# Fewer dense tiles in the first GCN layer: a new layer-0 unit schedule, filler slots and pacing of units against the adjacency build

A Trainium2 kernel in raw Bass, reviewed for correctness before it was run.

## The reference

~~~python
import numpy as np
import jax
import jax.numpy as jnp
def _softmax(x, axis=-1):
    return jax.nn.softmax(x, axis=axis)
def _gelu(x):
    return jax.nn.gelu(x, approximate=True)
def _silu(x):
    return jax.nn.silu(x)
def _sigmoid(x):
    return jax.nn.sigmoid(x)
def _layernorm(x, axis=-1, eps=1e-05):
    m = jnp.mean(x, axis=axis, keepdims=True)
    v = jnp.var(x, axis=axis, keepdims=True)
    return (x - m) / jnp.sqrt(v + eps)
def _scatter_add(tgt, idx, src, axis=0):
    return tgt.at[idx].add(src)
def _segment_sum(src, seg, n):
    return jax.ops.segment_sum(src, seg, n)
kernel_name = 'mk_gnn_ffn_d1_gnn_r8_d2da37'
def setup_inputs(seed: int=0):
    np.random.seed(seed)
    _w = jnp.asarray
    def _rec_inputs():
        import jax
        import jax.numpy as jnp
        _gk = jax.random.key(seed)
        x = -0.0003713 + 1 * jax.random.normal(jax.random.fold_in(_gk, 1), (6250, 256), jnp.float32)
        src = jax.random.randint(jax.random.fold_in(_gk, 2), (200000,), 0, 6250, jnp.int32)
        dst = jnp.minimum((6250 * jax.random.uniform(jax.random.fold_in(_gk, 3), (200000,)) ** 2.0).astype(jnp.int32), 49999)
        _o = jnp.argsort(dst, stable=True)
        src = src[_o]
        dst = dst[_o]
        return (x, src, dst)
    x, src, dst = _rec_inputs()
    def _L0_gnn_setup():
        import jax, jax.numpy as jnp
        import numpy as np
        N_NODES = 6250
        def _gcn_norm(edge_index, num_nodes):
            src, dst = (edge_index[0], edge_index[1])
            loop = jnp.arange(num_nodes, dtype=src.dtype)
            src = jnp.concatenate([src, loop])
            dst = jnp.concatenate([dst, loop])
            deg = jax.ops.segment_sum(jnp.ones_like(dst, dtype=jnp.float32), dst, num_segments=num_nodes)
            dinv = jax.lax.rsqrt(deg)
            norm = dinv[src] * dinv[dst]
            return (src, dst, norm)
        def _gcn_conv(x, W, b, src, dst, norm, num_nodes):
            h = x @ W
            msg = h[src] * norm[:, None]
            agg = jax.ops.segment_sum(msg, dst, num_segments=num_nodes)
            return agg + b
        key = jax.random.key(seed)
        ks = jax.random.split(key, 8)
        in_dim, hidden_dim, out_dim = (256, 256, 256)
        x = jax.random.normal(ks[0], (N_NODES, in_dim), dtype=jnp.float32)
        edge_index = jax.random.randint(ks[1], (2, 200000), 0, N_NODES, dtype=jnp.int32)
        def glorot(k, fan_in, fan_out):
            s = jnp.sqrt(6.0 / (fan_in + fan_out)).astype(jnp.float32)
            return jax.random.uniform(k, (fan_in, fan_out), jnp.float32, -s, s)
        return {'x': x, 'W1': glorot(ks[2], in_dim, hidden_dim), 'b1': jnp.zeros((hidden_dim,), jnp.float32), 'W2': glorot(ks[3], hidden_dim, hidden_dim), 'b2': jnp.zeros((hidden_dim,), jnp.float32), 'W3': glorot(ks[4], hidden_dim, out_dim), 'b3': jnp.zeros((out_dim,), jnp.float32), 'edge_index': edge_index}
    _L0_gnn_all = _L0_gnn_setup()
    _L0_gnn_in = {k: v for k, v in _L0_gnn_all.items() if k in ('W1', 'b1', 'W2', 'b2', 'W3', 'b3')}
    del _L0_gnn_all
    def _L0_ffn_setup():
        import jax, jax.numpy as jnp
        import numpy as np
        B, S, D = (8, 512, 256)
        H = 4 * D
        CAPACITY = 0.5
        key = jax.random.key(seed)
        ks = jax.random.split(key, 6)
        x = jax.random.normal(ks[0], (B, S, D), dtype=jnp.float32)
        attention_mask = jnp.zeros((B, 1, 1, S), dtype=jnp.float32)
        wr = jax.random.normal(ks[1], (D, 1), dtype=jnp.float32) * 0.02
        br = jnp.zeros((1,), dtype=jnp.float32)
        w1 = jax.random.normal(ks[2], (D, H), dtype=jnp.float32) * 0.02
        b1 = jnp.zeros((H,), dtype=jnp.float32)
        w2 = jax.random.normal(ks[3], (H, D), dtype=jnp.float32) * 0.02
        b2 = jnp.zeros((D,), dtype=jnp.float32)
        return {'x': x, 'attention_mask': attention_mask, 'wr': wr, 'br': br, 'w1': w1, 'b1': b1, 'w2': w2, 'b2': b2}
    _L0_ffn_all = _L0_ffn_setup()
    _L0_ffn_in = {k: v for k, v in _L0_ffn_all.items() if k in ('attention_mask', 'wr', 'br', 'w1', 'b1', 'w2', 'b2')}
    del _L0_ffn_all
    return {'x': x, 'src': src, 'dst': dst, 'L0_gnn_W1': _L0_gnn_in['W1'], 'L0_gnn_b1': _L0_gnn_in['b1'], 'L0_gnn_W2': _L0_gnn_in['W2'], 'L0_gnn_b2': _L0_gnn_in['b2'], 'L0_gnn_W3': _L0_gnn_in['W3'], 'L0_gnn_b3': _L0_gnn_in['b3'], 'L0_ffn_attention_mask': _L0_ffn_in['attention_mask'], 'L0_ffn_wr': _L0_ffn_in['wr'], 'L0_ffn_br': _L0_ffn_in['br'], 'L0_ffn_w1': _L0_ffn_in['w1'], 'L0_ffn_b1': _L0_ffn_in['b1'], 'L0_ffn_w2': _L0_ffn_in['w2'], 'L0_ffn_b2': _L0_ffn_in['b2']}
def reference(x, src, dst, L0_gnn_W1, L0_gnn_b1, L0_gnn_W2, L0_gnn_b2, L0_gnn_W3, L0_gnn_b3, L0_ffn_attention_mask, L0_ffn_wr, L0_ffn_br, L0_ffn_w1, L0_ffn_b1, L0_ffn_w2, L0_ffn_b2):
    import jax
    import jax.numpy as jnp
    def _L0_gnn_ref(x, W1, b1, W2, b2, W3, b3, edge_index):
        import jax, jax.numpy as jnp
        import numpy as np
        N_NODES = 6250
        def _gcn_norm(edge_index, num_nodes):
            src, dst = (edge_index[0], edge_index[1])
            loop = jnp.arange(num_nodes, dtype=src.dtype)
            src = jnp.concatenate([src, loop])
            dst = jnp.concatenate([dst, loop])
            deg = jax.ops.segment_sum(jnp.ones_like(dst, dtype=jnp.float32), dst, num_segments=num_nodes)
            dinv = jax.lax.rsqrt(deg)
            norm = dinv[src] * dinv[dst]
            return (src, dst, norm)
        def _gcn_conv(x, W, b, src, dst, norm, num_nodes):
            h = x @ W
            msg = h[src] * norm[:, None]
            agg = jax.ops.segment_sum(msg, dst, num_segments=num_nodes)
            return agg + b
        num_nodes = x.shape[0]
        src, dst, norm = _gcn_norm(edge_index, num_nodes)
        h = jax.nn.relu(_gcn_conv(x, W1, b1, src, dst, norm, num_nodes))
        h = jax.nn.relu(_gcn_conv(h, W2, b2, src, dst, norm, num_nodes))
        return _gcn_conv(h, W3, b3, src, dst, norm, num_nodes)
    def _L0_ffn_ref(x, attention_mask, wr, br, w1, b1, w2, b2):
        import jax, jax.numpy as jnp
        import numpy as np
        B, S, D = (8, 512, 256)
        H = 4 * D
        CAPACITY = 0.5
        b, s, d = x.shape
        weights = (jnp.einsum('bsd,do->bso', x, wr) + br)[..., 0]
        k = max(1, int(CAPACITY * s))
        kk = k - 1 if k > 1 else 1
        _, idx = jax.lax.top_k(weights, k)
        sel_idx = idx[:, :kk]
        sel = jnp.take_along_axis(x, sel_idx[:, :, None], axis=1)
        h = jax.nn.gelu(jnp.einsum('bkd,dh->bkh', sel, w1) + b1)
        y = jnp.einsum('bkh,hd->bkd', h, w2) + b2
        w_sel = jnp.take_along_axis(weights, sel_idx, axis=1)
        y = y * w_sel[..., None]
        batch_idx = jnp.arange(b)[:, None]
        processed = jnp.zeros_like(x).at[batch_idx, sel_idx].set(y)
        return processed + x
    edge_index = jnp.stack([src, dst])
    x = x + _L0_gnn_ref(_layernorm(x, axis=-1), L0_gnn_W1, L0_gnn_b1, L0_gnn_W2, L0_gnn_b2, L0_gnn_W3, L0_gnn_b3, edge_index)
    x = x + _L0_ffn_ref(_layernorm(x, axis=-1)[None], L0_ffn_attention_mask, L0_ffn_wr, L0_ffn_br, L0_ffn_w1, L0_ffn_b1, L0_ffn_w2, L0_ffn_b2)[0]
    return x
_drawn_inputs = setup_inputs
def setup_inputs(seed=0):
    import zlib
    import numpy as np
    out = dict(_drawn_inputs(seed))
    spreads = {'L0_gnn_b1': (0.0, 0.288),
     'L0_gnn_b2': (0.0, 0.1),
     'L0_gnn_b3': (0.0, 0.1),
     'L0_ffn_b1': (0.0, 0.8),
     'L0_ffn_b2': (0.0, 0.733)}
    factors = {'L0_gnn_W1': 7.881, 'L0_ffn_wr': 3.912, 'L0_ffn_w1': 4.614, 'L0_ffn_w2': 4.286}
    for name, (base, spread) in spreads.items():
        noise = np.random.default_rng([zlib.crc32(name.encode()), seed]).standard_normal(out[name].shape)
        drawn = base * np.exp(spread * noise) if base else spread * noise
        out[name] = jnp.asarray(drawn.astype(out[name].dtype))
    for name, factor in factors.items():
        out[name] = (out[name] * factor).astype(out[name].dtype)
    return out
~~~

## The kernel before

This version passed the check below.

Parts that the change does not touch are left out, as marked.

~~~python
from contextlib import ExitStack
import math
import numpy as np
import concourse.bass as bass
from concourse import mybir
ALU = mybir.AluOpType
ACT = mybir.ActivationFunctionType
AX = mybir.AxisListType
F32 = mybir.dt.float32
F16 = mybir.dt.float16
I32 = mybir.dt.int32
RED = bass.bass_isa.ReduceOp
P = 128
D = 256
HALVES = D // P
N = 6250
TILES = -(-N // P)
NP = TILES * P
LAST = N - (TILES - 1) * P
E = 200000
EJ = 13
ET = P * EJ
ETILES = -(-E // P)
PAD = 8191
MARGIN = 3.9
DENSE = (32, 32, 34)
TD, GATHERED = max(DENSE), min(DENSE)
TWICE = TD - GATHERED
TS = TILES - GATHERED
W = 4
WC = W * TILES
def quota(base, width):
    reach = [math.sqrt(min(d, N) / N) for d in (base, base + width)]
    n = E * (reach[1] - reach[0])
    return max(1, math.ceil((n + MARGIN * math.sqrt(n)) / P))
def steps_of(t, w):
    return sum(quota(P * t + i, w) for i in range(0, P, w))
WIDTH_OF = [min((4, 3), key=lambda w: steps_of(t, w) * (400 + TILES * w)) for t in range(TD)]
BASE = [P * t + i for t in range(TD) for i in range(0, P, WIDTH_OF[t])]
WIDTH = [min(WIDTH_OF[t], P - i) for t in range(TD) for i in range(0, P, WIDTH_OF[t])]
QUOTA = [quota(P * t + i, WIDTH_OF[t]) for t in range(TD) for i in range(0, P, WIDTH_OF[t])]
DWIN = len(BASE)
SPARSE0 = DWIN + 1
BASE += [TD * P] + [P * (GATHERED + i) for i in range(TS)]
WIDTH += [0] + [P] * TS
QUOTA += [0] + [quota(P * (GATHERED + i), P) for i in range(TS)]
WN = len(BASE)
WCOLS = -(-WN // P)
WNS = WCOLS * P
DSTEPS = sum(QUOTA[:SPARSE0])
CHD = -(-DSTEPS // P)
SSTEPS = sum(QUOTA[SPARSE0:])
CHS = -(-SSTEPS // P)
CH = CHD + CHS
SBASE = CHD * P
FIRST = [sum(QUOTA[:w]) if w < SPARSE0 else SBASE + sum(QUOTA[SPARSE0:w]) for w in range(WNS + 1)]
SFIRST = [sum(QUOTA[SPARSE0:SPARSE0 + i]) for i in range(TS + 1)]
WINDOW_OF = {FIRST[w] + i: w for w in range(WN) for i in range(QUOTA[w])}
TILE_WINDOW = [BASE.index(P * t) for t in range(TD)] + [DWIN]
DENSE_SETS = sorted(set(DENSE))
IDLE_WINDOWS = [(TILE_WINDOW[d] if d < TD else DWIN, SPARSE0 + d - GATHERED) for d in DENSE_SETS]
def runs_of(first, last, same):
    out, a = [], first
    for w in range(first, last):
        if w + 1 == last or not same(w):
            out.append((a, w + 1))
            a = w + 1
    return out
BASE_RUNS = runs_of(0, TD, lambda t: WIDTH_OF[t + 1] == WIDTH_OF[t])
STEP_RUNS = runs_of(0, WN, lambda w: QUOTA[w + 1] == QUOTA[w] and w + 1 != SPARSE0)
PICKS = [(k, max(a, k * P), min(b, k * P + P)) for k in range(WCOLS) for a, b in STEP_RUNS
         if QUOTA[a] and max(a, k * P) < min(b, k * P + P)]
PICK_AT = [P * (k + 1) + FIRST[k * P] for k in range(WCOLS)]
PICK_SIZE = P * (WCOLS + 1) + SBASE + SSTEPS
SPANS = [(c, k) for c in range(CH) for k in range(WCOLS)
         if any(WINDOW_OF.get(s, -1) // P == k for s in range(c * P, c * P + P))]
TILE_SPANS = [(c, t) for c in range(CHD) for t in range(TD)
              if any(WINDOW_OF[s] in range(TILE_WINDOW[t], TILE_WINDOW[t + 1]) for s in range(c * P, min(c * P + P, DSTEPS)))]
BATCHES = [[0]] + [list(range(c, min(c + 2, CHD))) for c in range(1, CHD, 2)] + [
    list(range(c, min(c + 2, CH))) for c in range(CHD, CH, 2)]
BATCH_AT = [0, 6] + [32 + 4 * b for b in range(len(BATCHES) - 2)]
FIRST_CHUNKS = 3
assert all(k == 0 for c, k in SPANS if c < FIRST_CHUNKS)
PER_BANK = {4: 2, 3: 3}
def groups_of():
    out = []
    for t in range(TD):
        per = 2 * PER_BANK[WIDTH_OF[t]]
        for w in range(TILE_WINDOW[t], TILE_WINDOW[t + 1], per):
            out.append((t, w, min(w + per, TILE_WINDOW[t + 1])))
    return out
EGROUPS = groups_of()
GROUP_OF = {w: v for v, (t, a, b) in enumerate(EGROUPS) for w in range(a, b)}
NPAIR = -(-DSTEPS // 2)
RING = 8
EVACS = len(EGROUPS)
PER_TILE = EVACS // TD
ASLOTS = 3
GR = 16
HOTS = 24
LAG = 5
AHEAD = 8
KC = 7
GROUPS = TILES // KC
HID = 4 * D
HM = HID // P
KEEP = max(1, int(0.5 * N)) - 1
EPS = 1e-5
BN = 6
NORMS = (7, 7, 7, 7, 7, 7, 5, 2)
NORM_FROM = [sum(NORMS[:g]) for g in range(len(NORMS) + 1)]
SLOTS = -(-KEEP // P)
LAST_SLOT = KEEP - (SLOTS - 1) * P
BLOCK = 4
BLOCKS = [range(0, 1)] + [range(c, min(c + BLOCK, SLOTS)) for c in range(1, SLOTS, BLOCK)]
BLOCK_OF = {s: (c, s - b[0]) for c, b in enumerate(BLOCKS) for s in b}
ROUNDS = [(27, 15), (23, 15), (19, 15), (15, 15), (11, 15), (7, 15), (3, 15), (0, 7)]
SPARSE_FROM = (4 * TILES + 4, 300, 300)
SPARSE_TO = [n * TILES - 30 for n in DENSE]
PAUSE = (9, 5, 5)
def steps_gathered(t):
    return QUOTA[SPARSE0 + t - GATHERED]
def merged(layer):
    dense = [(t, i) for t in range(DENSE[layer]) for i in range(TILES)]
    sparse = []
    for t in range(DENSE[layer], TILES):
        sparse += [(t, i) for i in range(1 + steps_gathered(t))] + [None] * PAUSE[layer]
    sparse, n, out = sparse[:-PAUSE[layer]], 0, []
    for d, u in enumerate(dense):
        out.append(u)
        while n < len(sparse) and (d + 1 - SPARSE_FROM[layer]) * len(sparse) >= (n + 1) * (SPARSE_TO[layer] - SPARSE_FROM[layer]):
            out += [sparse[n]] if sparse[n] else []
            n += 1
    return out
SEQUENCES = [merged(l) for l in range(3)]
ORDERS = [sorted(range(TILES), key=lambda t: max(n for n, u in enumerate(s) if u[0] == t)) for s in SEQUENCES]
Q = ORDERS[0] + ORDERS[1] + ORDERS[2]
UNIT = [(l * TILES + ORDERS[l].index(t), i) for l, s in enumerate(SEQUENCES) for t, i in s]
UNITS = len(UNIT)
START = [min(u for u, (p, i) in enumerate(UNIT) if p == q) for q in range(len(Q))]
END = [max(u for u, (p, i) in enumerate(UNIT) if p == q) + 1 for q in range(len(Q))]
SPILL_AT = [END[0], START[TILES] + 170, START[2 * TILES] + 170]
OVER_AT = [SPILL_AT[0] + 45, SPILL_AT[1] + 60, SPILL_AT[2] + 60]
def sum_units():
    out = []
    for q in range(len(Q)):
        u = max(END[q], OVER_AT[q // TILES] + 14)
        out.append(max(u, out[-1] + 15) if q % TILES else u)
    return out
SUM_AT = sum_units()
TURN_AT = [u + 12 for u in SUM_AT]
PROD_AT = [u + 26 for u in SUM_AT]
EXTRA_IN_AT = [OVER_AT[q // TILES] if q % TILES < 2 else SUM_AT[q - 2] + 1 for q in range(len(Q))]
EXTRA_AT = [min(max(EXTRA_IN_AT[q] + 10, SUM_AT[q] - 12), SUM_AT[q]) for q in range(len(Q))]
IS_DENSE = [Q[q] < DENSE[q // TILES] for q in range(len(Q))]
DENSE_Q = [q for q in range(len(Q)) if IS_DENSE[q]]
SPARSE_Q = [q for q in range(len(Q)) if not IS_DENSE[q]]
DENSE_NO = {q: d for d, q in enumerate(DENSE_Q)}
SPARSE_STEP = {q: sum(steps_gathered(Q[p]) for p in SPARSE_Q if p < q) for q in SPARSE_Q}
TILE_PAIR = [FIRST[TILE_WINDOW[n]] // 2 for n in range(TD)] + [NPAIR]
SKEW = 3
EASE = 24
def units_until(n):
    x = n if n <= EASE or not TWICE else EASE + (n - EASE) * (DENSE[0] - 1 - EASE) / (DENSE[0] - EASE)
    x = min(x, DENSE[0] - 1 + (0.3 if n > DENSE[0] else 0))
    t = int(x)
    whole = END[DENSE_Q[t - 1]] if t else 0
    return whole + int((x - t) * (END[DENSE_Q[t]] - whole))
def due_units():
    due = []
    ends = [units_until(n) for n in range(TD)]
    for j in range(NPAIR):
        total = 0
        for n in range(1, TD):
            a, b = TILE_PAIR[n] + SKEW, TILE_PAIR[n + 1] + SKEW
            done = min(max(j + 1 - a, 0), b - a) / (b - a)
            total += int(done * (ends[n] - ends[n - 1]))
        due.append(total)
    return due
DUE = due_units()
SCAN = TILE_PAIR[1]
AHEAD_OF_STEPS, BEFORE = 2, 4
PRODUCT_AT = [t - BEFORE if t < BEFORE else 1 + 2 * (t - BEFORE) for t in range(TILES)]
STATS_BEFORE = 20
EARLY_ROWS = 6
REST_AT, STEPS_FROM, STEPS_AT = 6, 8, 25
NEXT_AT, WORST_AT, ROUNDS_AT = 28, 31, 34
BOUND_AT = (38, 42, 46, 50)
SPILL_FIRST_AT = 82
DIGITS_AT = BATCH_AT[-1] + 6
GE_AT = [DIGITS_AT + 2 + 2 * r for r in range(W + 1)]
SPARSE_DEG_END = DIGITS_AT + 2 + (TS - TWICE + 1) // 2
COUNTED_AT = max(SPARSE_DEG_END, GE_AT[-1] + 2)
COUNTS_AT = COUNTED_AT + 4
SPOTS_OF_AT = COUNTS_AT + 2
DEGREES_AT = SPOTS_OF_AT + 12
DINV_AT = DEGREES_AT + 4
assert BATCH_AT[-1] < SPILL_FIRST_AT < DEGREES_AT
LOW_AT = DINV_AT + 3
SETTLED_OF = [max(b + 1 for b, cs in enumerate(BATCHES) if cs[0] < CHD and cs[0] <= min(2 * j + 1, DSTEPS - 1) // P) if j < SCAN else 0
              for j in range(NPAIR)]
MEASURE_AT = PROD_AT[TILES - 1] + 1
FETCHED = [(l, n) for l in (1, 2) for n in range(DENSE[l])]
FETCH_AT = [DUE[-1] if m == 0 or m < 4 and TD - 4 + m >= DENSE[0] else END[DENSE_Q[TD - 4 + m]] if m < 4 else END[DENSE_Q[DENSE[0] + m - 4]]
            for m in range(len(FETCHED))]
PE_LOOPS = 1
def by_unit(table):
    out = {}
    for i, u in enumerate(table):
        out.setdefault(u, []).append(i)
    return out
SUMS = by_unit(SUM_AT)
LOWS = by_unit(PROD_AT[:2 * TILES])
STEP_UNIT = [u for u, (q, i) in enumerate(UNIT) if not IS_DENSE[q] and i]
STEP_TILE = [SFIRST[Q[q] - GATHERED] + i - 1 for q, i in UNIT if not IS_DENSE[q] and i]
STEP_LAYER = [q // TILES for q, i in UNIT if not IS_DENSE[q] and i]
LAYER_STEP = [STEP_LAYER.index(l) for l in range(3)] + [len(STEP_LAYER)]
SPOT_GROUPS = [(g, min(g + 4, LAYER_STEP[l + 1])) for l in range(3) for g in range(LAYER_STEP[l], LAYER_STEP[l + 1], 4)]
SPOT_GROUP_OF = {g: n for n, (a, b) in enumerate(SPOT_GROUPS) for g in range(a, b)}
assert all(STEP_TILE[g] == STEP_TILE[a] + g - a for a, b in SPOT_GROUPS for g in range(a, b))
SPOTS = by_unit([STEP_UNIT[a] - 60 for a, b in SPOT_GROUPS])
PAIR_OUT_AT = [SUM_AT[2 * TILES + NORM_FROM[g + 1] - 1] + 75 for g in range(len(NORMS))]
def bank_table():
    banks, before, last, d = [], [], {}, 0
    for q in sorted(range(len(Q)), key=START.__getitem__):
        if not IS_DENSE[q]:
            b = 2
        elif q < TILES:
            b = 2 if Q[q] == 2 else (Q[q] + (Q[q] > 2)) % 2
        else:
            b, d = (3, 4, 5, 0, 1)[d % 5], d + 1
        banks.append((q, b))
        before.append((q, last.get(b, -1)))
        last[b] = q
    return dict(banks), dict(before)
BANK, BANK_BEFORE = bank_table()
TURNS = by_unit(TURN_AT[:2 * TILES])
EXTRAS = by_unit(EXTRA_AT)
PAIRS_OUT = by_unit(PAIR_OUT_AT)
EXTRA_INS = by_unit(EXTRA_IN_AT)
FETCHES = by_unit(FETCH_AT)
ROWS_OUT = by_unit([u + 8 for u in PROD_AT[:2 * TILES]])
LOOPS_AT = [START[DENSE_Q[n]] if n < DENSE[0] else DUE[TILE_PAIR[n + 1] - 1] for n in range(TD)]
STORES = by_unit([END[PE_LOOPS] + 4 if n == PE_LOOPS else DUE[TILE_PAIR[n + 1] - 1] for n in range(TD)])
THRESHOLDS = len(BASE_RUNS) + 3
EPSILON = THRESHOLDS + 1
FIRSTS = EPSILON + len(STEP_RUNS) + 1
CONSTANTS = FIRSTS + 2
LATER_CONSTANTS = 5
ALL_CONSTANTS = CONSTANTS + LATER_CONSTANTS + 8
def build(nc, x, x_turned, dst_rows, dst_over, dst_last, edges, gw, gb, wr, br, w1, b1, w2, b2, out):
    ctx = ExitStack()
    with ctx:
        def sb(name, shape, dt=F32):
            return ctx.enter_context(nc.sbuf_tensor(name, shape, dt))
        pair_dram = nc.dram_tensor("pair_dram", (NP, 2 * D), F32, kind="Internal").ap()
        space = {"a": sb("space_a", [P, TILES * D]), "b": sb("space_b", [P, TILES * D]),
                 "ring": sb("space_ring", [P, ASLOTS * TILES * P // 2]),
                 "tables": sb("space_tables", [P, max(SBASE + SBASE // 2 + RING * (WC + P),
                                               TILES * P // 2 + (KC + 3) * D)]),
                 "rows": sb("space_rows", [P, GR * D]), "work": sb("space_work", [P, 6 * D])}
        ones = sb("ones", [P, P])
        route = sb("route", [P, TILES])
        small, smalli = sb("small", [P, 24]), sb("smalli", [P, 8], I32)
        b1_sb, br_b = sb("b1_sb", [P, HM]), sb("br_b", [P, 1])
        gathered_in = [ctx.enter_context(nc.semaphore(f"gathered_in{i}")) for i in range(SLOTS)]
        with ExitStack() as inner:
            graph(nc, inner, space, gathered_in, ones, route, small, smalli, b1_sb, br_b, x, x_turned, dst_rows, dst_over, dst_last, edges, gw, gb, wr, br, b1, b2,
                  pair_dram)
        finish(nc, space, gathered_in, ones, route, small, smalli, pair_dram, br_b, w1, b1_sb, w2, out)
def graph(nc, ctx, space, gathered_in, ones, route, small, smalli, b1_sb, br_b, x, x_turned, dst_rows, dst_over, dst_last, edges, gw, gb, wr, br, b1, b2, pair_dram):
    def sb(name, shape, dt=F32):
        return ctx.enter_context(nc.sbuf_tensor(name, shape, dt))
    def sem(name):
        return ctx.enter_context(nc.semaphore(name))
    def dram(name, shape, dt=F32):
        return nc.dram_tensor(name, shape, dt, kind="Internal").ap()
    area_a, area_b, area_r, area_t, area_g, area_w = (space[n][:] for n in ("a", "b", "ring", "tables", "rows", "work"))
    adj = dram("adj", (TD, P, TILES * P), F16)
    tab_dram = dram("tab_dram", (WNS, 2 + len(DENSE_SETS)))
    deg_dram = dram("deg_dram", (NP, 1))
    extra = [dram(f"extra{l}", (NP, D)) for l in range(3)]
    row_dram = [dram(f"row_dram{l}", (NP, 2 * D), F16) for l in range(3)]
    over = area_a[:, 0:ET + 1]
    last = area_a[:, ET + 1:ET + 1 + ETILES]
    at = ET + 1 + ETILES
    lesser = [area_t[:, ET + i * ETILES:ET + (i + 1) * ETILES] for i in range(2)]
    which_row = area_a[:, at:at + WNS]
    const_rows = area_a[0:1, at + WNS:at + 3 * WNS].rearrange("p (i w) -> p i w", i=2)
    staged = [area_a[:, at + 3 * WNS + i * KC * D:at + 3 * WNS + (i + 1) * KC * D].rearrange("p (t d) -> p t d", t=KC)
              for i in range(2)]
    ge = area_a[:, 0:(W + 1) * SBASE // 2].bitcast(F16).rearrange("p (r s) -> p r s", r=W + 1)
    at = (W + 1) * SBASE // 2
    DEG0 = SFIRST[TWICE]
    DEGS = SSTEPS - DEG0
    high16 = area_a[:, at:at + DEGS * 8].bitcast(F16).rearrange("p (s n) -> p s n", n=16)
    low8 = area_a[:, at + DEGS * 8:at + DEGS * 12].bitcast(F16).rearrange("p (s n) -> p s n", n=8)
    at += DEGS * 12
    tile_hot = area_a[:, at:at + len(TILE_SPANS) * (P + 4) // 2].bitcast(F16).rearrange("p (i n) -> p i n", n=P + 4)
    pick = area_r[:, 0:PICK_SIZE]
    gathered = area_r[:, PICK_SIZE:PICK_SIZE + CH * 2 * P].bitcast(I32).rearrange("p (c e i) -> p c e i", c=CH, i=2)
    found_rows = area_g[:, 0:WCOLS * P].rearrange("p (k e) -> p k e", k=WCOLS)
    at = 11 * D
    whole_i, high_i = (area_g[:, at + i * DEGS:at + i * DEGS + DEGS].bitcast(I32) for i in range(2))
    high_s, low_s = (area_g[:, at + (2 + i) * DEGS:at + (2 + i) * DEGS + (DEGS + 1) // 2].bitcast(F16)[:, 0:DEGS]
                     for i in range(2))
    slots = [area_g[:, i * D:i * D + D].bitcast(F16) for i in range(GR)]
    def more_area(l):
        return area_g if l < 1 else area_t[:, TILES * P // 2:]
    def rows_of(l):
        return more_area(l)[:, 0:D].bitcast(F16)
    def old_of(l):
        return more_area(l)[:, D:2 * D]
    def sums_of(l):
        return more_area(l)[:, 2 * D:4 * D]
    def spot_of(l):
        return more_area(l)[:, 4 * D:4 * D + P // 2].bitcast(F16)
    def items_of(l):
        return more_area(l)[:, 5 * D:5 * D + 16], more_area(l)[:, 5 * D + 16:5 * D + 24].bitcast(I32)
    hots_area = sb("hots", [P, HOTS // 4, P, 4], F16)
    hots_f = hots_area[:].rearrange("p s n i -> p (s n i)").bitcast(F32)
    bias_rows = [hots_f[:, 0:D], area_w[:, 5 * D:6 * D]]
    key = area_t[:, 0:SBASE]
    slo = area_t[:, SBASE:SBASE + SBASE // 2].bitcast(F16)
    at = SBASE + SBASE // 2
    ohi = area_t[:, at:at + RING * WC].bitcast(F16).rearrange("p (r i n) -> p r i n", r=RING, i=2)
    olo = area_t[:, at + RING * WC:at + RING * (WC + P)].bitcast(F16).rearrange("p (r n i) -> p r n i", r=RING // 2, i=4)
    at = TILES * P // 2
    xn = area_t[:, at:at + KC * D].rearrange("p (i d) -> p i d", i=KC)
    wr_b, b2_b, b3_b = (area_t[:, at + KC * D + i * D:at + KC * D + i * D + D] for i in range(3))
    tiles16 = [area_r[:, i * at:i * at + at].bitcast(F16).rearrange("p (k d) -> p k d", k=TILES) for i in range(ASLOTS)]
    tiles16.append(area_t[:, 0:at].bitcast(F16).rearrange("p (k d) -> p k d", k=TILES))
    SLOT_OF = (3,) + tuple((TD - 4 + m) % ASLOTS for m in range(1, 4))
    hi_i = area_w[:, 0:D].bitcast(I32).rearrange("p (c e) -> p c e", c=2)
# ... lines 335 to 408 left out
    def ps(name, shape):
        return ctx.enter_context(nc.psum_tensor(name, shape, F32))
# ... lines 411 to 427 left out
    def bank(q):
        return (ag[0][:], ag[1][:], ag[2][:], pw[0][:, 0, :], pw[0][:, 1, :], pw[1][:, 0, :])[BANK[q]]
    with nc.Block() as block:
        @block.vector
        def _(dve):
# ... lines 433 to 486 left out
            def place_steps(i):
                c = (slice(0, FIRST_CHUNKS), slice(FIRST_CHUNKS, CH))[i]
                dve.wait_ge(p_steps, i + 1)
                done(dve.tensor_tensor(step_f[:, c], of_steps[i][:, :, 2], step_at[:, c], ALU.add))
                noted(dve.tensor_scalar(step_i[:, c], step_f[:, c], float(E), None, ALU.min), f"edges of steps {i}")
                done(dve.tensor_copy(step_base[:, c], of_steps[i][:, :, 0:2]), f"base of steps {i}")
            picks(True)
# ... lines 494 to 505 left out
            def scales(l, bound):
                base = 8 + 3 * l
                amax, scale, unscale = (small[:, base + i:base + i + 1] for i in range(3))
                done(dve.tensor_scalar(amax, bound, 2.0 ** -90, None, ALU.max))
                done(dve.tensor_scalar(smalli[:, l:l + 1], amax.bitcast(I32), 0x7F800000, None, ALU.bitwise_and))
                done(dve.tensor_scalar(scale.bitcast(I32), smalli[:, l:l + 1], -1.0, float((127 + 127 + 13) << 23), ALU.mult,
# ... lines 512 to 566 left out
            def compare_quotas():
                dve.wait_ge(p_next, 1)
                done(dve.tensor_tensor(edges_of, nexts, low, ALU.subtract))
                done(dve.scalar_tensor_tensor(edges_of, quota_col, float(-P), edges_of, ALU.mult, ALU.add))
                done(dve.tensor_reduce(worst, edges_of, AX.X, ALU.max), "worst")
                noted(dve.scalar_tensor_tensor(table[:, :, 0], quota_col, float(P), low, ALU.mult, ALU.add))
                noted(dve.tensor_copy(table[:, :, 1], thr_col))
# ... lines 574 to 578 left out
            def count_rounds():
                dve.wait_ge(p_worst, 1)
                done(dve.tensor_reduce(rounds_f[:, 0:1], worst_row[0:1], AX.X, ALU.max))
                done(dve.tensor_scalar(rounds_f[:, 0:1], rounds_f[:, 0:1], 0.0, float(P - 1), ALU.max, ALU.add))
                done(dve.tensor_copy(rounds_i[:, 0:1], rounds_f[:, 0:1]))
                done(dve.tensor_scalar(rounds_i[:, 0:1], rounds_i[:, 0:1], 7, None, ALU.arith_shift_right))
                done(dve.tensor_copy(rounds_f[:, 0:1], rounds_i[:, 0:1]))
                done(dve.tensor_tensor(rounds_f[:, 0:1], rounds_f[:, 0:1], rounds_f[:, 2:3], ALU.max))
                done(dve.tensor_scalar(rounds_f[:, 1:2], rounds_f[:, 0:1], 1.0, float(WN - 1), ALU.min, ALU.mult))
                noted(dve.tensor_scalar(rounds_f[:, 1:2], rounds_f[:, 1:2], 1.0, None, ALU.add))
                done(dve.tensor_scalar(rounds_f[:, 0:1], rounds_f[:, 0:1], 1.0, None, ALU.max))
                done(dve.tensor_copy(rounds_i[:], rounds_f[:, 0:2]), "rounds")
            def bounds(stage):
                if stage:
                    dve.wait_ge(p_sum, stage + 1)
                    done(dve.tensor_reduce(small[:, 1 + stage:2 + stage], bound_sum, AX.X, ALU.max), f"bound {stage}")
                if stage == 0:
                    noted(dve.tensor_tensor(absw, gw_sb[:, 0], gw_sb[:, 0], ALU.mult), "squares")
                elif stage < 3:
                    dve.wait_ge(weights_in, 112)
                    noted(dve.scalar_tensor_tensor(absw, gw_sb[:, stage], -1.0, gw_sb[:, stage], ALU.mult, ALU.max),
                          f"magnitudes {stage}")
                    noted(dve.tensor_reduce(small[:, 4 + stage:5 + stage], bias_rows[stage - 1], AX.X, ALU.max,
                                            apply_absolute_value=True))
            def one_hots(j):
# ... lines 604 to 648 left out
            def measure():
                dve.wait_ge(lo_s, TILES)
                done(dve.tensor_reduce(peaks, hh[1][:, :, 0:D], AX.X, ALU.max, apply_absolute_value=True))
                dve.tensor_reduce(small[:, 18:19], peaks, AX.X, ALU.max).then_inc(m_v, 1)
                dve.wait_ge(m_p, 1)
                done(dve.tensor_scalar(small[:, 19:20], small[:, 19:20], small[:, 13:14], 1.001, ALU.mult, ALU.mult))
# ... lines 655 to 701 left out
            at = {"u": -1}
            def upto(limit):
                for u in range(at["u"] + 1, limit + 1):
                    for q in SUMS.get(u, ()):
# ... lines 706 to 714 left out
                    for n in SPOTS.get(u, ()):
                        spot_steps(n)
                at["u"] = max(at["u"], limit)
            unpack(0)
            for j in range(SCAN):
# ... lines 720 to 737 left out
                if GE_AT[-1] <= j < COUNTS_AT:
                    n = -(-len(TILE_SPANS) // (COUNTS_AT - GE_AT[-1]))
                    hot_tiles((j - GE_AT[-1]) * n, min((j - GE_AT[-1] + 1) * n, len(TILE_SPANS)))
                if j == COUNTS_AT:
                    counts_of_steps()
# ... lines 743 to 754 left out
                if j >= LOW_AT:
                    n = -(-TILES // (SCAN - LOW_AT))
                    for t in range((j - LOW_AT) * n, min((j - LOW_AT + 1) * n, TILES)):
                        low_first(t)
                dve.wait_ge(settled, SETTLED_OF[j])
                one_hots(j)
            j = SCAN
            while j < NPAIR:
                one_hots(j)
                if j >= LAG:
                    upto(DUE[j - LAG])
                j += 1
            upto(UNITS + 300)
        @block.tensor
        def _(pe):
# ... lines 770 to 798 left out
            def pair(j):
                for s in range(2 * j, min(2 * j + 2, DSTEPS)):
                    step(s)
            def unit(u):
# ... lines 803 to 806 left out
                if IS_DENSE[q]:
                    if i == 0:
                        if l == 0 and t == PE_LOOPS:
                            pe.wait_ge(evac, PER_TILE * (t + 1))
                        elif l == 0:
                            pe.wait_ge(looped, t + (t < PE_LOOPS))
                        else:
                            m = DENSE_NO[q] - DENSE[0]
                            pe.wait_ge(a_in[SLOT_OF[m % 4]], 16 * (m // 4 + 1))
                    a = tiles16[t % ASLOTS if l == 0 else SLOT_OF[(DENSE_NO[q] - DENSE[0]) % 4]]
                    first_of_layer = q % TILES == 0
                    k = ORDERS[l - 1][i] if l and first_of_layer else i
# ... lines 819 to 824 left out
                    if own and i == 0:
                        pe.matmul(bank(q), ident16[:], hh[l][:, t, :], start=True, stop=False)
                    mm = pe.matmul(bank(q), a[:, k, :], hh[l][:, k, :], start=i == 0 and not own, stop=i == TILES - 1)
                    if i == TILES - 1:
                        mm.then_inc(agg_d, 1)
# ... lines 830 to 929 left out
            for j in range(SCAN):
# ... lines 931 to 952 left out
                if j == DIGITS_AT + 2:
                    pe.wait_ge(c_dve, steps["digits"])
                i0 = TWICE + 2 * (j - DIGITS_AT - 2)
                for i in range(i0, min(i0 + 2, TS)) if DIGITS_AT + 2 <= j < SPARSE_DEG_END else ():
                    for s in range(SFIRST[i], SFIRST[i + 1]):
                        mm = pe.matmul(sparse_degrees[:, i * 8:i * 8 + 8], high16[:, s - DEG0, :], low8[:, s - DEG0, :],
# ... lines 959 to 973 left out
                if SPOTS_OF_AT <= j < DEGREES_AT:
                    per = -(-TD // (DEGREES_AT - SPOTS_OF_AT))
                    for t in range((j - SPOTS_OF_AT) * per, min((j - SPOTS_OF_AT + 1) * per, TD)):
                        mine = [i for i, (c, e) in enumerate(TILE_SPANS) if e == t]
                        for i in mine:
# ... lines 979 to 983 left out
                if j == DEGREES_AT:
                    for l in range(8):
                        pe.matmul(degrees[:, TD:TILES], sel[:, l, :], degs[:, TWICE * 8:].rearrange("h (t l) -> h l t", l=8)[:, l], start=False,
                                  stop=False, skip_group_check=True)
                if j == SPILL_FIRST_AT:
# ... lines 989 to 1002 left out
        def _(act):
            act.preload_act_table(ACT.Sqrt)
            def stat_op(n):
# ... lines 1006 to 1009 left out
                if i < KC:
                    ins = act.activation(tiles[:, i], tiles[:, i], ACT.Copy, accum_out=total[:, g * KC + i:g * KC + i + 1])
                elif i == KC:
                    act.wait_ge(moment, n)
                    ins = act.activation(minus_mean[:, s], total[:, s], ACT.Copy, scale=-1.0 / D)
                elif i < 15:
                    t = g * KC + i - 8
                    act.wait_ge(moment, max(n - 3, 16 * g + 8))
                    ins = act.activation(junk[i % 4], tiles[:, i - 8], ACT.Square, bias=minus_mean[:, t:t + 1],
                                         accum_out=spread_of[:, t:t + 1])
# ... lines 1020 to 1040 left out
            def evac_group(v):
                t, a, b = EGROUPS[v]
                if v % PER_TILE == 0 and t >= ASLOTS:
                    if t - ASLOTS < DENSE[0]:
                        act.wait_ge(agg_d, t - ASLOTS + 1)
                    act.wait_ge(a_stored[t % ASLOTS], 16 * (t // ASLOTS))
# ... lines 1047 to 1089 left out
            at = {"u": -1}
            def upto(limit):
                for u in range(at["u"] + 1, limit + 1):
                    for q in TURNS.get(u, ()):
# ... lines 1094 to 1102 left out
                    for q in SUMS.get(u, ()):
                        if q >= 2 * TILES and q - 2 * TILES + 1 in NORM_FROM:
                            root_x(NORM_FROM.index(q - 2 * TILES + 1) - 1)
                at["u"] = max(at["u"], limit)
            act.wait_ge(last_in, 16)
            act.wait_ge(c_dve, steps["signs"])
# ... lines 1109 to 1126 left out
            for j in range(SCAN):
# ... lines 1128 to 1133 left out
                if j in PRODUCT_AT:
                    out_first(PRODUCT_AT.index(j))
                while done_stats < min(STATS_BEFORE + (j + 1) * 4 // 3, 16 * GROUPS):
                    stat_op(done_stats)
                    done_stats += 1
# ... lines 1139 to 1143 left out
                if j == COUNTS_AT + 1:
                    act.wait_ge(counted_s, 1)
                    act.wait_ge(c_dve, steps["counts read"])
                    act.activation(degs[:, TWICE * 8:], sparse_degrees[:, TWICE * 8:], ACT.Copy).then_inc(degs_copied, 1)
                if j == SPILL_FIRST_AT:
                    spill(-1)
# ... lines 1150 to 1152 left out
                if j >= LOW_AT:
                    per = -(-TILES // (SCAN - LOW_AT))
                    if j == LOW_AT:
                        act.wait_ge(c_dve, steps["factors 1"])
                    for t in range((j - LOW_AT) * per, min((j - LOW_AT + 1) * per, TILES)):
                        high_first(t)
                while v < EVACS and (FIRST[EGROUPS[v][2] - 1] + QUOTA[EGROUPS[v][2] - 1] - 1) // 2 <= j:
                    evac_group(v)
                    v += 1
            while v < EVACS:
                upto(DUE[(FIRST[EGROUPS[v][2] - 1] + QUOTA[EGROUPS[v][2] - 1] - 1) // 2 - 1])
                evac_group(v)
                v += 1
            upto(UNITS + 300)
        @block.gpsimd
        def _(pool):
            small_ok = dict(allow_small_or_imprecise_dtypes=True)
            for a, b in BASE_RUNS:
                wa, wb, w = TILE_WINDOW[a], TILE_WINDOW[b], WIDTH_OF[a]
                pool.iota(const_rows[:, 0, wa:wb].rearrange("p (t i) -> p t i", t=b - a),
                          pattern=[[P, b - a], [w, (wb - wa) // (b - a)]], base=P * a, channel_multiplier=0,
                          **small_ok).then_inc(c_pool, 1)
            pool.memset(const_rows[:, 0, DWIN:SPARSE0], float(TD * P)).then_inc(c_pool, 1)
            pool.iota(const_rows[:, 0, SPARSE0:WN], pattern=[[P, TS]], base=GATHERED * P, channel_multiplier=0,
                      **small_ok).then_inc(c_pool, 1)
# ... lines 1178 to 1231 left out
            def spill(l):
# ... lines 1233 to 1235 left out
                item = more[:, 8:10 + len(DENSE_SETS)]
                which_set = 2 + DENSE_SETS.index(DENSE[l] if l >= 0 else TD)
                wide = item[:, which_set:which_set + 1]
                which_i, edge_i, pair_i, target_i = more_i[:, 0:1], more_i[:, 1:2], more_i[:, 2:4], more_i[:, 4:5]
# ... lines 1240 to 1242 left out
                with pool.Fori(0, again):
                    each(pool.memset(which, 0.0))
                    with pool.Fori(0, inner):
# ... lines 1246 to 1248 left out
                        each(pool.tensor_tensor(edge, item[:, 0:1], start_of, ALU.add))
                        each(pool.tensor_scalar(edge_i, edge, float(E), None, ALU.min))
                        moved(pool.indirect_dma_start(pair_i, None, edges, bass.IndirectOffsetOnAxis(edge_i, 0)))
                        each(pool.tensor_copy(node, pair_i[:, 0:1]))
# ... lines 1253 to 1297 left out
            for g in range(LAYER_STEP[1]):
                while n_looped < TD and LOOPS_AT[n_looped] <= (STEP_UNIT[g - GR] + 40 if g >= GR else LOOPS_AT[1]):
                    add_loops(n_looped)
                    n_looped += 1
                fetch_row(g)
            while n_looped < TD:
                add_loops(n_looped)
                n_looped += 1
            for l in range(1, 3):
# ... lines 1307 to 1312 left out
                if l == 1:
                    pool.wait_ge(m_v, 1)
                    pool.partition_all_reduce(small[:, 19:20], small[:, 18:19], P, RED.max).then_inc(m_p, 1)
                for g in range(LAYER_STEP[l] + AHEAD, LAYER_STEP[l + 1]):
                    fetch_row(g)
        @block.sync
        def _(sp):
# ... lines 1320 to 1366 left out
            def fetch_tile(m):
                l, n = FETCHED[m]
                before_it = TD - 4 + m
                if m == 0:
                    sp.wait_ge(used, DSTEPS)
                elif m < 4:
                    if before_it < DENSE[0]:
                        sp.wait_ge(agg_d, before_it + 1)
                    sp.wait_ge(a_stored[before_it % ASLOTS], 16 * (before_it // ASLOTS + 1))
                else:
                    sp.wait_ge(agg_d, DENSE[0] + m - 4 + 1)
                if l == 1 or n >= DENSE[1]:
                    sp.wait_ge(a_stored[n % ASLOTS], 16 * (n // ASLOTS + 1))
                slot = SLOT_OF[m % 4]
# ... lines 1381 to 1424 left out
def finish(nc, space, gathered_in, ones, route, small, smalli, pair_dram, br_b, w1, b1_sb, w2, out):
    with ExitStack() as ctx:
        def sem(name):
            return ctx.enter_context(nc.semaphore(name))
# ... lines 1429 to 1469 left out
        psz = [ctx.enter_context(nc.psum_tensor(f"fp{i}", [P, 512], F32)) for i in range(8)]
# ... lines 1471 to 1477 left out
        def width(s):
            return P if s < SLOTS - 1 else LAST_SLOT
        def ended(c):
            return BLOCKS[c][-1] + 1
        with nc.Block() as block:
            @block.sync
# ... lines 1484 to 1664 left out
_INS = ["x", "L0_gnn_W1", "L0_gnn_b1", "L0_gnn_W2", "L0_gnn_b2", "L0_gnn_W3", "L0_gnn_b3",
        "L0_ffn_wr", "L0_ffn_br", "L0_ffn_w1", "L0_ffn_b1", "L0_ffn_w2", "L0_ffn_b2"]
def kernel(**inputs):
# ... lines 1668 to 1671 left out
    def give(name, array):
        arrays[f"in_{name}"] = array
        a[name] = nc.dram_tensor(f"in_{name}", array.shape, mybir.dt.from_np(array.dtype), kind="ExternalInput").ap()
# ... lines 1675 to 1680 left out
    give("dst_rows", padded.reshape(P * EJ, P))
    give("dst_over", np.stack([np.concatenate([padded[max(p * ET - 1, 0):][:1], padded[p * ET:p * ET + ET]]) for p in range(P)]))
    give("dst_last", padded[P - 1::P][:ETILES].reshape(1, ETILES).copy())
    give("edges", np.stack([np.pad(dst, (0, P), constant_values=PAD), np.pad(src, (0, P))], axis=1).astype(np.int32))
    out = nc.dram_tensor("out", (N, D), F32, kind="ExternalOutput").ap()
# ... lines 1686 to 1688 left out
    r = run_bass_kernel_spmd(nc, [arrays], core_ids=[0])
    return r.results[0]["out"]
~~~

## The change

The first layer now aggregates only 28 destination tiles with dense adjacency matmuls and gathers the other 21 by edge rows. Dense tiles 28 to 33 are still built, but only for layers 1 and 2. Filler slots (`FILL`) stretch the layer's gathered steps over the time in which those last tiles are built. `units_until` is re-paced through `UNITS_UPTO` so that layer 0 is almost finished when the build ends.

~~~diff
--- before.py
+++ after.py
@@ -22,9 +22,9 @@
 ET = P * EJ
 ETILES = -(-E // P)
 PAD = 8191
 MARGIN = 3.9
-DENSE = (32, 32, 34)
+DENSE = (28, 32, 34)
 TD, GATHERED = max(DENSE), min(DENSE)
 TWICE = TD - GATHERED
 TS = TILES - GATHERED
 W = 4
@@ -115,25 +115,28 @@
 BLOCKS = [range(0, 1)] + [range(c, min(c + BLOCK, SLOTS)) for c in range(1, SLOTS, BLOCK)]
 BLOCK_OF = {s: (c, s - b[0]) for c, b in enumerate(BLOCKS) for s in b}
 ROUNDS = [(27, 15), (23, 15), (19, 15), (15, 15), (11, 15), (7, 15), (3, 15), (0, 7)]
 SPARSE_FROM = (4 * TILES + 4, 300, 300)
-SPARSE_TO = [n * TILES - 30 for n in DENSE]
+FILL = (28 * max(TD - DENSE[0] - 2, 0), 0, 0)
+SPARSE_TO = [n * TILES - 30 + f + (20 if f else 0) for n, f in zip(DENSE, FILL)]
 PAUSE = (9, 5, 5)
 def steps_gathered(t):
     return QUOTA[SPARSE0 + t - GATHERED]
 def merged(layer):
-    dense = [(t, i) for t in range(DENSE[layer]) for i in range(TILES)]
+    dense = [(t, i) for t in range(DENSE[layer]) for i in range(TILES)] + [None] * FILL[layer]
     sparse = []
     for t in range(DENSE[layer], TILES):
         sparse += [(t, i) for i in range(1 + steps_gathered(t))] + [None] * PAUSE[layer]
-    sparse, n, out = sparse[:-PAUSE[layer]], 0, []
+    sparse, n, out, upto = sparse[:-PAUSE[layer]], 0, [], [0]
     for d, u in enumerate(dense):
-        out.append(u)
+        out += [u] if u else []
         while n < len(sparse) and (d + 1 - SPARSE_FROM[layer]) * len(sparse) >= (n + 1) * (SPARSE_TO[layer] - SPARSE_FROM[layer]):
             out += [sparse[n]] if sparse[n] else []
             n += 1
-    return out
-SEQUENCES = [merged(l) for l in range(3)]
+        upto.append(len(out))
+    return out, upto
+SEQUENCES = [merged(l)[0] for l in range(3)]
+UNITS_UPTO = merged(0)[1]
 ORDERS = [sorted(range(TILES), key=lambda t: max(n for n, u in enumerate(s) if u[0] == t)) for s in SEQUENCES]
 Q = ORDERS[0] + ORDERS[1] + ORDERS[2]
 UNIT = [(l * TILES + ORDERS[l].index(t), i) for l, s in enumerate(SEQUENCES) for t, i in s]
 UNITS = len(UNIT)
@@ -158,15 +161,18 @@
 DENSE_NO = {q: d for d, q in enumerate(DENSE_Q)}
 SPARSE_STEP = {q: sum(steps_gathered(Q[p]) for p in SPARSE_Q if p < q) for q in SPARSE_Q}
 TILE_PAIR = [FIRST[TILE_WINDOW[n]] // 2 for n in range(TD)] + [NPAIR]
 SKEW = 3
-EASE = 24
+EASE = 16
 def units_until(n):
-    x = n if n <= EASE or not TWICE else EASE + (n - EASE) * (DENSE[0] - 1 - EASE) / (DENSE[0] - EASE)
-    x = min(x, DENSE[0] - 1 + (0.3 if n > DENSE[0] else 0))
-    t = int(x)
-    whole = END[DENSE_Q[t - 1]] if t else 0
-    return whole + int((x - t) * (END[DENSE_Q[t]] - whole))
+    end = DENSE[0] + 1
+    if n <= EASE:
+        at = n * TILES
+    elif n <= end:
+        at = EASE * TILES + (n - EASE) * (DENSE[0] - EASE) * TILES // (end - EASE)
+    else:
+        at = DENSE[0] * TILES + (n - end) * FILL[0] // (TD - 1 - end)
+    return UNITS_UPTO[min(at, len(UNITS_UPTO) - 1)]
 def due_units():
     due = []
     ends = [units_until(n) for n in range(TD)]
     for j in range(NPAIR):
~~~

## The check

The check is the build for the chip, then a run in the instruction-level simulator with its race detector on. The run must end, and the outputs must be finite and agree with the reference within bounds. The ways it can end:

A. it passes
B. a data race: two accesses to the same memory (SBUF, PSUM or DRAM) that nothing orders, a PSUM bank conflict among them
C. a semaphore race: a wait that different increments can meet, or an increment or clear that is not ordered with a wait and can change what the wait sees
D. deadlock or hang: instructions wait on each other for ever, whether the build finds the cycle, the simulator stops, or the run times out
E. NaN or inf turns up in an output or on the way
F. wrong values: finite, but they differ from the reference by more than the check allows
G. a read of memory that was never written or still holds another tile's data, or an access out of bounds
H. the build refuses the kernel: no space, an operand or instruction that the hardware rules do not allow, or a check of the builder such as low-precision accumulation
I. the chip stops the program with an error

## The review, before the run

Parts of the kernel are hidden, so some waits are inferred from their neighbours.

**Shapes and space.**
- `TD` stays 34, so the dense windows and `DSTEPS` (about 2017, `SBASE` 2048) do not move.
- `TS` goes from 17 to 21 and `WN` from about 1271 to 1275, so `WCOLS` stays 10.
- Quotas 23, 23, 22, 22 join, so `SSTEPS` goes from 330 to 420 and `CH` from 19 to 20. The batch count stays 11.
- `area_r` needs 3876 + 5120 = 8996 of 9408 columns.
- `DEGS` stays 287.
- `item` becomes `more[:, 8:13]` of 16 columns.

No visible view overflows.

**A slots.** Evacuation of tile t waits `agg_d >= t-2` only while t-3 < 28. The tightest case is t = 30, which needs all 28 dense tiles. `units_until(29)` is exactly dense index 1372, so PE reaches it before it needs the third group. This is the same zero margin as before. Tiles 31 to 33 rely on `a_stored`, which is enough because layer 0 never reads 28 to 30. `fetch_tile(1..3)` waits on the stores of 31, 32 and 33. Safe.

**Layer-0 tail.** `FILL[0]` = 28·4 = 112. `sparse` has 441 units and 180 pauses (621 entries), spread over dense indices 200 to 1474. Entry s lands at dense index 200 + ceil((s+1)·1274/621). At index 1372 all tiles through 46 are placed. Tiles 47 and 48 (35 units) then follow as units 1778 to 1812 with no dense units between, because a `None` adds no unit. The other tables still measure distance in units: `STEP_UNIT[a] - 60` and `STEP_UNIT[g - GR] + 40`.

The resulting pace is `ends[28]` = 1713, `ends[29]` = 1778, then 1785, 1797, 1804, 1813, with 16 pairs per tile.

**Spot ring, DVE against PE.** `hots` holds 24 steps, six groups of four. Group a can be written only after PE has used step a-21. DVE writes it inside `upto` at unit `STEP_UNIT[a] - 60`.
- With dense units interleaved, 21 steps span about 64 units, so the rule holds.
- At a = 408, `STEP_UNIT` = 1801, so DVE writes at unit 1741. It must wait for step 387, which is unit 1779.
- DVE reaches unit 1741 through `upto(DUE[j - LAG])` right after `one_hots(j)` with j = T29+14 (T29 = `TILE_PAIR[29]`). PE can then run only to `DUE[j]` = 1713 + 48 = 1761 before it needs `one_hots(j+1)`, which stands behind the blocked write.
- Group a = 404 already fails. It is written at unit 1736 and needs step 383 at unit 1762, while PE can reach only 1757.

DVE waits for PE and PE waits for DVE. In the old version 24 steps always had dense units between them here.

**Pool order, a second cycle.** `LOOPS_AT[31]` = 1794 and `STEP_UNIT[381] + 40` = 1796, so `add_loops(31)` precedes `fetch_row(397)`. Step 397 is unit 1789, which PE runs after pair T31+9. Tile 31's evacuation ends only at pair T31+15. The Pool would wait for evacuation, while PE waits for a row the Pool has not requested. For n = 28, 29 and 30 the needed steps (1731, 1779, 1785) come after `DUE`, so those are safe; n = 30 has two units of margin.

**Sparse bank 2, a third tight place.** Tile 48 starts at unit 1797. The sum of tile 47 is at 1802, because `SUM_AT` spaces sums by 15. With the pauses empty, DVE would need `one_hots` far past the eight-pair ring to reach it.

**Races and semaphore counts.** `looped`, `agg_d` and `a_stored` still count in tile order. DRAM rows and bank order come from the recomputed tables. Layers 1 and 2 keep their sequences. Nothing new looks unordered.

**Numerics.** Moving four tiles from dense to gathered keeps the same sum. The spill table gains a third `DENSE_SETS` column with the matching idle ranges.

The least trusted place is the spot-ring lead of 60 units over the last groups of layer 0. Each engine runs its own stream in order and meets the others only through semaphores (the Trainium skill, "Trainium Architecture — The Big Picture"), so nothing breaks such a cycle.

Chances: A 5%, B 3%, C 2%, D 83%, E 1%, F 2%, G 1%, H 3%, I 0%.

Forecast: D

## The result

The version deadlocked.

~~~text
DeadlockException: Deadlock detected!
simulate(): machine quiescent with 27 timeline(s) still parked — deadlock:
  core 0 I-13597: parked on DeviceAcquire { device: Engine { engine: PE, component: WAIT_STAGE }, role: OTHER, parts: DeviceParts { mask: 65535, mode: 0 } }
  core 0 I-13597: parked on SemWait { wait: SyncWait { sync_type: semaphore, id: 165, ant_name: Some("hot"), wait_mode: sem_ge_imm, wait_value: Some(946), wait_reg: None }, receive_overhead_ns: 29 }
  core 0 I-13598: parked on DeviceAcquire { device: Engine { engine: PE, component: WAIT_STAGE }, role: OTHER, parts: DeviceParts { mask: 65535, mode: 0 } }
  core 0 I-13599: parked on DeviceAcquire { device: Engine { engine: PE, component: WAIT_STAGE }, role: OTHER, parts: DeviceParts { mask: 65535, mode: 0 } }
  core 0 I-13600: parked on DeviceAcquire { device: Engine { engine: PE, component: WAIT_STAGE }, role: OTHER, parts: DeviceParts { mask: 65535, mode: 0 } }
  core 0 I-13602: parked on DeviceAcquire { device: Engine { engine: PE, component: WAIT_STAGE }, role: OTHER, parts: DeviceParts { mask: 65535, mode: 0 } }
  core 0 I-21126: parked on SemWait { wait: SyncWait { sync_type: semaphore, id: 166, ant_name: Some("used"), wait_mode: sem_ge_imm, wait_value: Some(1894), wait_reg: None }, receive_overhead_ns: 8 }
  core 0 I-21129: parked on DeviceAcquire { device: Engine { engine: Activation, component: WAIT_STAGE }, role: OTHER, parts: DeviceParts { mask: 65535, mode: 0 } }
  core 0 I-23811: parked on SemWait { wait: SyncWait { sync_type: semaphore, id: 167, ant_name: Some("evac"), wait_mode: sem_ge_imm, wait_value: Some(240), wait_reg: None }, receive_overhead_ns: 35 }
  core 0 I-23814: parked on DeviceAcquire { device: Engine { engine: Pool, component: WAIT_STAGE }, role: OTHER, parts: DeviceParts { mask: 65535, mode: 0 } }
  core 0 I-27016: parked on SemWait { wait: SyncWait { sync_type: semaphore, id: 168, ant_name: Some("loops_added"), wait_mode: sem_ge_imm, wait_value: Some(29), wait_reg: None }, receive_overhead_ns: 0 }
  core 0 I-4610: parked on SemWait { wait: SyncWait { sync_type: semaphore, id: 185, ant_name: Some("gathered_used"), wait_mode: sem_ge_imm, wait_value: Some(384), wait_reg: None }, receive_overhead_ns: 7 }
  core 0 I-4612: parked on DeviceAcquire { device: Engine { engine: DVE, component: WAIT_STAGE }, role: OTHER, parts: DeviceParts { mask: 65535, mode: 0 } }
  core 0 I-4613: parked on DeviceAcquire { device: Engine { engine: DVE, component: WAIT_STAGE }, role: OTHER, parts: DeviceParts { mask: 65535, mode: 0 } }
[cut]
~~~

## The repair

A later version passed the same check. Against the failing version:

~~~diff
--- before.py
+++ after.py
@@ -218,41 +218,43 @@
 SUMS = by_unit(SUM_AT)
 LOWS = by_unit(PROD_AT[:2 * TILES])
 STEP_UNIT = [u for u, (q, i) in enumerate(UNIT) if not IS_DENSE[q] and i]
 STEP_TILE = [SFIRST[Q[q] - GATHERED] + i - 1 for q, i in UNIT if not IS_DENSE[q] and i]
 STEP_LAYER = [q // TILES for q, i in UNIT if not IS_DENSE[q] and i]
 LAYER_STEP = [STEP_LAYER.index(l) for l in range(3)] + [len(STEP_LAYER)]
 SPOT_GROUPS = [(g, min(g + 4, LAYER_STEP[l + 1])) for l in range(3) for g in range(LAYER_STEP[l], LAYER_STEP[l + 1], 4)]
 SPOT_GROUP_OF = {g: n for n, (a, b) in enumerate(SPOT_GROUPS) for g in range(a, b)}
 assert all(STEP_TILE[g] == STEP_TILE[a] + g - a for a, b in SPOT_GROUPS for g in range(a, b))
-SPOTS = by_unit([STEP_UNIT[a] - 60 for a, b in SPOT_GROUPS])
+SPOTS = by_unit([max([STEP_UNIT[a] - 60] + [STEP_UNIT[y - 1] + 1 for x, y in SPOT_GROUPS[max(n - HOTS // 4, 0):max(n - HOTS // 4 + 1, 0)]])
+                 for n, (a, b) in enumerate(SPOT_GROUPS)])
 PAIR_OUT_AT = [SUM_AT[2 * TILES + NORM_FROM[g + 1] - 1] + 75 for g in range(len(NORMS))]
 def bank_table():
-    banks, before, last, d = [], [], {}, 0
+    banks, before, last, d = {}, [], {}, 0
     for q in sorted(range(len(Q)), key=START.__getitem__):
         if not IS_DENSE[q]:
-            b = 2
+            free = [2] + [b for b in (0, 1) if q < TILES and all(END[p] <= START[q] for p in DENSE_Q if p < TILES and banks.get(p, b) == b)]
+            b = min(free, key=lambda b: END[last[b]] if b in last else 0)
         elif q < TILES:
             b = 2 if Q[q] == 2 else (Q[q] + (Q[q] > 2)) % 2
         else:
             b, d = (3, 4, 5, 0, 1)[d % 5], d + 1
-        banks.append((q, b))
+        banks[q] = b
         before.append((q, last.get(b, -1)))
         last[b] = q
-    return dict(banks), dict(before)
+    return banks, dict(before)
 BANK, BANK_BEFORE = bank_table()
 TURNS = by_unit(TURN_AT[:2 * TILES])
 EXTRAS = by_unit(EXTRA_AT)
 PAIRS_OUT = by_unit(PAIR_OUT_AT)
 EXTRA_INS = by_unit(EXTRA_IN_AT)
 FETCHES = by_unit(FETCH_AT)
 ROWS_OUT = by_unit([u + 8 for u in PROD_AT[:2 * TILES]])
-LOOPS_AT = [START[DENSE_Q[n]] if n < DENSE[0] else DUE[TILE_PAIR[n + 1] - 1] for n in range(TD)]
+LOOPS_AT = [START[DENSE_Q[n]] if n < DENSE[0] else DUE[TILE_PAIR[n + 1] - 1] + 44 for n in range(TD)]
 STORES = by_unit([END[PE_LOOPS] + 4 if n == PE_LOOPS else DUE[TILE_PAIR[n + 1] - 1] for n in range(TD)])
 THRESHOLDS = len(BASE_RUNS) + 3
 EPSILON = THRESHOLDS + 1
 FIRSTS = EPSILON + len(STEP_RUNS) + 1
 CONSTANTS = FIRSTS + 2
 LATER_CONSTANTS = 5
 ALL_CONSTANTS = CONSTANTS + LATER_CONSTANTS + 8
 def build(nc, x, x_turned, dst_rows, dst_over, dst_last, edges, gw, gb, wr, br, w1, b1, w2, b2, out):
     ctx = ExitStack()
~~~

## Which parts matter

Each of these was run through the same check:

- only the part of the repair at lines 238 to 241 (from `banks.append((q, b))`) of the failing version: was refused by the build ("IndexError: list assignment index out of range /   line 242, in <module>: BANK, BANK_BEFORE = bank_table() /   line 238, in bank_table: banks[q] = b")
- only the part of the repair at lines 249 to 249 (from `LOOPS_AT = [START[DENSE_Q[n]] if n < DENSE[0] else DUE[TILE_PAIR[n + 1`) of the failing version: deadlocked, as before
- the repair without its part at lines 227 to 233 (from `SPOTS = by_unit([STEP_UNIT[a] - 60 for a, b in SPOT_GROUPS])`) of the failing version: was refused by the build ("IndexError: list assignment index out of range /   line 242, in <module>: BANK, BANK_BEFORE = bank_table() /   line 238, in bank_table: banks[q] = b")
- the repair without its part at lines 249 to 249 (from `LOOPS_AT = [START[DENSE_Q[n]] if n < DENSE[0] else DUE[TILE_PAIR[n + 1`) of the failing version: deadlocked, as before

## Why

**The fault.** `SPOTS = by_unit([STEP_UNIT[a] - 60 for a, b in SPOT_GROUPS])` writes each group of four one-hots 60 units ahead of its use, in a ring of `HOTS` = 24 steps. That is safe only while 24 gathered steps, plus the pairs that release them, span enough units. The change moves tiles 47 and 48 behind the last dense unit. `FILL` supplies `None` there, which adds no unit, so the last steps stand almost back to back.

**Numbers.** The quotas give dense tiles of 281, 135, 97, 86, 86, then 9×64, 11×43 and 9×32 steps, so `DSTEPS` = 2022. Tile 29 starts at step 1862, which is pair 931, and ends at step 1893. `DUE` climbs from 1713 to 1778 over pairs 934 to 949.

- Step 404 is unit 1796, so group [404, 408) is due on DVE at unit 1736. It takes the slot of group [380, 384). Step 383 is unit 1762.
- `DUE[939]` = 1713 + int(6·65/16) = 1737 is the first value past 1736. With `LAG` = 5, DVE calls `upto` with it right after `one_hots(944)`.
- The spot write waits `gathered_used` >= 384. `one_hots(945)` stands behind it.
- PE has `DUE[944]` = 1757 and waits `hot` >= 946 for pair 945. Unit 1762 stands behind that pair.

DVE and PE wait for each other. The other parked engines follow. ACT needs `used` >= 1894, the end of tile 29. Pool needs `evac` >= 240 = 8·30, also tile 29. `loops_added` >= 29 fits the store of that tile. The lines that increment `hot` are left out, but one per pair fits every number.

**The repair.** The new `SPOTS` puts each group no earlier than one unit after the last step of the group six before it. Group 404 moves to unit 1763, which DVE reaches after `one_hots(951)`. PE runs unit 1762 long before it needs pair 952. This removes the cycle rather than hiding it.

`LOOPS_AT` + 44 removes a second cycle. In the failing order `LOOPS_AT[31]` = 1794 and `STEP_UNIT[381] + 40` = 1796, so `add_loops(31)` stands before `fetch_row(397)`. Step 397 is unit 1789, before tile 31's last pair in PE's order. Pool would wait for that evacuation while PE waits for the row. With 44 added the value is 1838, and the largest `STEP_UNIT[g - GR] + 40` is 1835, so every layer-0 row fetch goes before `add_loops(31)`.

**What the runs decide.** `LOOPS_AT` alone deadlocked, so at least some of the rest of the repair is needed. The repair without `LOOPS_AT` deadlocked, so that line is needed too. Both runs that took `banks[q] = b` without lines 227 to 233 stopped on an `IndexError`, because `banks = {}` sits in those lines, with `SPOTS` and the new bank choice. They say nothing about either cure.

**What stays open.** No run has `SPOTS` and `LOOPS_AT` without the bank change. By count the bank change matters: in the failing version tiles 47 and 48 both use bank 2. Tile 48 starts at unit 1797, while the sum of tile 47 is at 1802. DVE reaches 1802 only after `one_hots(998)`, while PE comes to unit 1797 around pair 984, more than the `RING` of 8 apart. The new table puts tile 47 in bank 1 and tile 48 in bank 2 behind tile 46. That PE waits for this sum lies in lines left out, and the cycle is not run. The bank lines cannot cure the spot cycle, because `SPOTS` does not depend on `BANK`.

## On a chip

Yes, the chip would hang too: DVE and PE each stop on a semaphore that only a later instruction of the other can raise, and the counts come from the code's own order. The Trainium skill's "Debugging Trainium Hangs" names an unsatisfiable set of semaphore waits as a cause of a hang; no chip run is shown.

## The review in hindsight

The review was right, and the step that decided it is "Group a = 404 already fails. It is written at unit 1736 and needs step 383 at unit 1762, while PE can reach only 1757." The tool shows the same stop: `gathered_used` >= 384 on DVE and `hot` >= 946 on PE, which is the pair after `one_hots(944)`.

It worked because it took unit numbers from the recomputed tables, then placed the DVE write and the PE step relative to `one_hots(j)` in each engine's own order, instead of trusting the fixed lead of 60.

The second cycle, `add_loops(31)` before `fetch_row(397)`, is supported as well: the repair without its `LOOPS_AT` line still deadlocked, though where that run stopped is not shown. The third place, bank 2 for tiles 47 and 48, is one the repair also changes, but no run isolates it.

One real slip is "`DSTEPS` (about 2017". The quotas sum to 2022. It did no harm, since the argument counts from the start of tile 29. It also opens with group 408, which is never reached, before naming 404 as the group that stops first.

## What to carry to other kernels

When a schedule change packs steps more densely, recheck every fixed lead measured in schedule units, such as "write 60 units ahead" or "fetch 40 units ahead", against the ring it fills. For each such producer, find the instruction it blocks behind it and the consumer step that frees its slot, and see which stands first in each engine's order. Work through the tail, where interleaved work runs out. Removing one cycle may only expose the next: here two separate parts of the repair were needed before the kernel stopped deadlocking.
